# A change to a kernel

A Trainium2 kernel in raw Bass. Each change is traced through the code before it is run; then its result is given, and at the end why.

## The inputs

From the reference program:

~~~python
kernel_name = 'mk_adaln_d1_jaxref_r2_a8e631'
~~~

The reference program's inputs, by name, type and shape:

~~~text
L0_attn_x: float32 [2, 4096, 512]
L0_attn_time_maa_x: float32 [512]
L0_attn_time_maa_wkvrg: float32 [5, 512]
L0_attn_tm_w1: float32 [512, 160]
L0_attn_tm_w2: float32 [5, 32, 512]
L0_attn_time_decay: float32 [512]
L0_attn_td_w1: float32 [512, 64]
L0_attn_td_w2: float32 [64, 512]
L0_attn_time_faaaa: float32 [16, 32]
L0_attn_Wr: float32 [512, 512]
L0_attn_Wk: float32 [512, 512]
L0_attn_Wv: float32 [512, 512]
L0_attn_Wg: float32 [512, 512]
L0_attn_Wo: float32 [512, 512]
L0_attn_ln_w: float32 [512]
L0_attn_ln_b: float32 [512]
L0_ffn_w_gate: float32 [1408, 512]
L0_ffn_w_up: float32 [1408, 512]
L0_ffn_w_down: float32 [512, 1408]
L0_c: float32 [2, 512]
L0_wmod: float32 [512, 3072]
~~~

## The kernel

This version passes the check below. Parts that the changes do not touch are left out, as marked.

~~~python
from contextlib import ExitStack
import concourse.bass as bass
from concourse import mybir
import numpy as np
F32 = mybir.dt.float32
U8 = mybir.dt.uint8
U32 = mybir.dt.uint32
ALU = mybir.AluOpType
ACT = mybir.ActivationFunctionType
AX_X = mybir.AxisListType.X
P = 128
B, T, C = 2, 4096, 512
H, K = 16, 32
G = C // P
HG = P // K
A_RANK, D_RANK = 32, 64
NMIX = 5
TC = 128
NI = T // TC
BT = B * TC
# ... lines 21 to 27 left out
I_FF = 1408
# ... lines 29 to 45 left out
        self.sem = ctx.enter_context(nc.semaphore(name))
# ... lines 47 to 49 left out
def after(eng, signal, chunk, k=None):
# ... lines 51 to 62 left out
def gate_of(dve, row, psum, above, below, step):
    n = 0
    for b in range(B):
        dve.tensor_scalar(above[:, b * C:(b + 1) * C], psum[b][:], 0.0, None, ALU.is_ge).then_inc(step, 1)
        dve.tensor_scalar(below[:, b * C:(b + 1) * C], psum[b][:], 0.0, None, ALU.is_lt).then_inc(step, 1)
    dve.wait_ge(step, 2 * B)
    for b in range(B):
        a, z = above[:, b * C:(b + 1) * C], below[:, b * C:(b + 1) * C]
# ... lines 71 to 74 left out
def attention(nc, x1, x, maa_x, maa, tm_w1, tm_w2, decay, td_w1, td_w2, faaaa, Wr, Wk, Wv, Wg, Wo,
              ln_w, ln_b, c_in, wmod, ident_in, diag_in, pick_in, ni=NI):
    with ExitStack() as ctx:
        ctx.enter_context(nc.allow_non_contiguous_dma(reason="per-channel columns, a few hundred bytes each"))
        def sb(name, shape, dt=F32):
            return ctx.enter_context(nc.sbuf_tensor(name, shape, dt))
        def sig(name, per, step=1):
            return Signal(ctx, nc, name, per, step)
        bank = [ctx.enter_context(nc.psum_tensor(f"bank{i}", [P, 512], F32)) for i in range(8)]
        DELTA, PROJ, SC, XB, YB = bank[0:2], bank[2:4], bank[4:6], bank[6], bank[7]
        w_r, w_k, w_v, w_g, w_o = (sb(n, [P, G, C]) for n in ("w_r", "w_k", "w_v", "w_g", "w_o"))
        w_tm1 = sb("w_tm1", [P, G, NMIX * A_RANK])
        w_tm2 = sb("w_tm2", [P, NMIX, C])
        w_td1 = sb("w_td1", [P, G, D_RANK])
        w_td2 = sb("w_td2", [P, C])
# ... lines 90 to 92 left out
        row_ga = sb("row_ga", [P, B, C])
        row_lnw, row_lnb = sb("row_lnw", [P, C]), sb("row_lnb", [P, C])
# ... lines 95 to 98 left out
        x_tok = sb("x_tok", [P, B, C])
        shared = sb("shared", [P, B, C])
# ... lines 101 to 127 left out
        ytok = xtmp = sb("ytok", [P, B, C])
        ysum, yvar, yrs = sb("ysum", [P, B * H]), sb("yvar", [P, B * H]), sb("yrs", [P, B * H])
        g_tok = sb("g_tok", [P, B, C])
        ynT = sb("ynT", [P, B, G, TC])
        xres = sb("xres", [P, B, C])
        c_t, c_s = sb("c_t", [P, G, B]), sb("c_s", [P, G, B])
        c_b = rT[:].rearrange("p g b t -> p (g b t)").rearrange("p (b g t) -> p b g t", b=B, g=G)
# ... lines 135 to 137 left out
        mod_loaded = ctx.enter_context(nc.semaphore("mod_loaded"))
        zeroed = ctx.enter_context(nc.semaphore("zeroed"))
        c_ready = ctx.enter_context(nc.semaphore("c_ready"))
        cb_ready = ctx.enter_context(nc.semaphore("cb_ready"))
# ... lines 142 to 144 left out
        with nc.Block() as blk:
            @blk.sync
            def _(sp):
                def load(dst, src):
                    sp.dma_start(dst, src).then_inc(loaded, 16)
                    n_loads[0] += 1
                sp.dma_start(kvar[:, 0:2].rearrange("p a g b t -> p (a g b t)").rearrange("p (g n) -> p g n", g=G),
                             wmod[:, 0:C].rearrange("(g p) n -> p g n", p=P)).then_inc(mod_loaded, 16)
                sp.dma_start(kvar[:, 2:4].rearrange("p a g b t -> p (a g b t)").rearrange("p (g n) -> p g n", g=G),
                             wmod[:, C:2 * C].rearrange("(g p) n -> p g n", p=P)).then_inc(mod_loaded, 16)
                sp.dma_start(rcol[:].rearrange("p a b -> p (a b)")[:, 0:G * C].rearrange("p (g n) -> p g n", g=G),
                             wmod[:, 2 * C:3 * C].rearrange("(g p) n -> p g n", p=P)).then_inc(mod_loaded, 16)
                for g in range(G):
                    sp.dma_start(c_t[:, g, :], c_in[:, g * P:(g + 1) * P].rearrange("b p -> p b")).then_inc(mod_loaded, 16)
                for dst, src in ((w_r, Wr), (w_k, Wk), (w_v, Wv), (w_g, Wg), (w_o, Wo), (w_tm1, tm_w1), (w_td1, td_w1)):
                    load(dst[:], src.rearrange("(g p) n -> p g n", p=P))
                sp.wait_ge(zeroed, 1)
# ... lines 162 to 175 left out
                sp.wait_ge(loaded, 16 * n_loads[0])
# ... lines 177 to 187 left out
            def _(act):
                act.wait_ge(mod_loaded, 16 * (3 + G))
                nc.scalar.activation(c_s[:], c_t[:], ACT.Silu).then_inc(c_ready, 1)
            @blk.vector
            def _(dve):
# ... lines 193 to 197 left out
                dve.wait_ge(c_ready, 1)
                for b in range(B):
                    last = nc.vector.tensor_copy(c_b[:, b], c_s[:, :, b:b + 1].to_broadcast([P, G, P]))
                last.then_inc(cb_ready, 1)
                dve.wait_ge(mod_done, 1)
                nc.vector.tensor_copy(col_sa[:].rearrange("p g b -> p (g b)"), bank[0][:, 0:G * B])
                nc.vector.tensor_scalar(col_ca[:].rearrange("p g b -> p (g b)"), bank[0][:, 8:8 + G * B], 1.0, None, ALU.add)
                gate_of(dve, row_ga, bank[1:3], sx[:].rearrange("p g b t -> p (g b t)"), xxx[:].rearrange("p g b t -> p (g b t)"), set_step)
# ... lines 206 to 210 left out
            def _(pe):
                pe.wait_ge(c_ready, 1)
                pe.wait_ge(mod_loaded, 16 * (3 + G))
                for part, src in enumerate((kvar[:, 0:2], kvar[:, 2:4])):
                    w = src.rearrange("p a g b t -> p (a g b t)").rearrange("p (g n) -> p g n", g=G)
                    for g in range(G):
                        for k in range(G):
                            nc.tensor.matmul(bank[0][:, 8 * part + 2 * g:8 * part + 2 * g + 2], w[:, k, g * P:(g + 1) * P],
                                             c_s[:, k, :], start=(k == 0), stop=(k == G - 1))
                pe.wait_ge(cb_ready, 1)
                w = rcol[:].rearrange("p a b -> p (a b)")[:, 0:G * C].rearrange("p (g n) -> p g n", g=G)
                for b in range(B):
                    for k in range(G):
                        last = nc.tensor.matmul(bank[1 + b][:], c_b[:, b, k, :], w[:, k, :], start=(k == 0), stop=(k == G - 1))
# ... lines 225 to 282 left out
        def sp_body(sp, i, do_p, do_w, more):
            c = i - 1
            if do_w:
                after(sp, x1_stored, c - 1)
                sp.dma_start(xres[:], x[:, tok(c), :].rearrange("b t n -> t b n")).then_inc(xres_loaded.sem, 16)
            if do_p and more:
                after(sp, xn_done, i)
                sp.dma_start(x_tok[:], x[:, tok(i + 1), :].rearrange("b t n -> t b n")).then_inc(x_loaded.sem, 16)
            if do_w:
                after(sp, x1_done, c)
                sp.dma_start(x1[:, tok(c), :].rearrange("b t n -> t b n"), xres[:]).then_inc(x1_stored.sem, 16)
# ... lines 294 to 365 left out
        def pe_tm1(pe, c, part):
            after(pe, xxx_done, c)
            after(pe, hT_done, c)
            lo, hi, o = ((0, P, 0), (P, NMIX * A_RANK, BT))[part]
            for k in range(G):
                last = nc.tensor.matmul(PROJ[0][0:hi - lo, o:o + BT], w_tm1[:, k, lo:hi],
# ... lines 372 to 673 left out
        def dve_xn(dve, c):
            after(dve, rstd_done, c)
            after(dve, norm, c - 2, 3)
            for b in range(B):
                last = nc.vector.tensor_scalar(xn[:, b], x_tok[:, b], mv[:, b, 0:1], rstd[:, b:b + 1], ALU.subtract, ALU.mult)
            last.then_inc(xn_done.sem, 1)
        ln_step = sig("ln_step", 2)
        def dve_sx(dve, c):
# ... lines 682 to 685 left out
            nc.vector.tensor_tensor(sx[:].rearrange("p g b t -> p (g b) t"), h0, h1, ALU.subtract).then_inc(sx_done.sem, 1)
# ... lines 687 to 775 left out
        def dve_A(dve, c, n):
# ... lines 777 to 794 left out
            for j, (m, keep, lo, hi) in enumerate(((4, 1, S1, S2), (4, 2, S2, S3), (4, 3, S3, M1), (16, 4, M1, M2), (16, 8, M2, M3), (16, 12, M3, X0))):
                k, r = m - keep, 32 // m
                dst = a.rearrange("p g (r m) -> p g r m", m=m)[:, :, :, keep:]
                src = (sc[:, :, lo:hi] if lo < M1 else scm[:, :, lo - M1:hi - M1]).rearrange("p g (r k) -> p g r k", k=k)
                msk = pick[:, o:o + hi - lo].rearrange("p (r k) -> p r k", k=k).unsqueeze(1).to_broadcast([P, G, r, k])
                settled_then(dve, mod_used, A_step, c, 10 * n + 1 + j)
                nc.vector.copy_predicated(dst, msk, src).then_inc(A_step.sem, 1)
                o += hi - lo
# ... lines 803 to 826 left out
        def dve_norm3(dve, c):
# ... lines 828 to 830 left out
            nc.vector.tensor_tensor(ytok[:], ytok[:], row_lnw[:].unsqueeze(1).to_broadcast([P, B, C]), ALU.mult).then_inc(norm.sem, 1)
            after(dve, norm, c, 5)
            nc.vector.tensor_tensor(ytok[:], ytok[:], row_lnb[:].unsqueeze(1).to_broadcast([P, B, C]), ALU.add).then_inc(nstep.sem, 1)
# ... lines 834 to 867 left out
                dve_g(dve, c)
                dve_norm1(dve, c)
            if do_p:
                dve_mix(dve, i, 2)
                if more:
                    dve_ln(dve, i + 1)
            if do_w:
                dve_norm2(dve, c)
            if do_p:
                dve_ww(dve, i)
                if more:
                    dve_xn(dve, i + 1)
            if do_w:
                dve_norm3(dve, c)
            if do_p:
                dve_mix(dve, i, 3)
                dve_der_w(dve, i)
                dve_mix(dve, i, 4)
                dve_der_r(dve, i)
            if do_w:
                dve_out(dve, c, 0)
                if not do_p:
                    dve_out(dve, c, 1)
        def run(eng, body):
            body(eng, 0, True, False, True)
            body(eng, 1, True, True, ni > 2)
            if ni > 3:
                with eng.Fori(2, ni - 1) as i:
                    body(eng, i, True, True, True)
            if ni > 2:
                body(eng, ni - 1, True, True, False)
            body(eng, ni, False, True, False)
        with nc.Block() as blk:
            @blk.sync
            def _(sp):
                sp.dma_start(x_tok[:], x[:, 0:TC, :].rearrange("b t n -> t b n")).then_inc(x_loaded.sem, 16)
                run(sp, sp_body)
                sp.wait_ge(x1_stored.sem, 16 * ni)
            @blk.tensor
            def _(pe):
                run(pe, pe_body)
            @blk.scalar
            def _(act):
                run(act, act_body)
            @blk.gpsimd
            def _(pool):
                pool_rstd(pool, 0)
                run(pool, pool_body)
            @blk.vector
            def _(dve):
                dve_ln(dve, 0)
                dve_xn(dve, 0)
                run(dve, dve_body)
W_SLICES = [(0, 480), (480, 944), (944, 1408)]
KF = I_FF // P
NBX, NBH = C // NB, I_FF // NB
F16 = mybir.dt.float16
MAGIC = 1.5 * 2.0 ** 22
HEAD = 256.0
def feed_forward(nc, out, x1, w_gate, w_up, w_down, c_in, wmod, ident_in, nt=2 * NI):
    with ExitStack() as ctx:
        ctx.enter_context(nc.allow_non_contiguous_dma(reason="per-channel columns, a few hundred bytes each"))
        def sb(name, shape, dt=F32, stack=ctx):
            return stack.enter_context(nc.sbuf_tensor(name, shape, dt))
        def sig(name, per, step=1):
            return Signal(ctx, nc, name, per, step)
        bank = [ctx.enter_context(nc.psum_tensor(f"fbank{i}", [P, 512], F32)) for i in range(8)]
        gT, uT = sb("gT", [P, 2, G, I_FF], F16), sb("uT", [P, 2, G, I_FF], F16)
        dT = sb("dT", [P, 2, KF, C], F16)
        row_cb, row_sb, row_gb = sb("row_cb", [P, B, C]), sb("row_sb", [P, B, C]), sb("row_gb", [P, B, C])
        ident, ident16 = sb("ident_f", [P, P]), sb("ident16", [P, P], F16)
        undo = sb("undo", [P, 3])
        neg_half = sb("neg_half_f", [P, 1])
        with ExitStack() as tmp:
            def ts(name, shape, dt=F32):
                return sb(name, shape, dt, tmp)
            raw_g, raw_u, raw_d = ts("raw_g", [P, KF, C]), ts("raw_u", [P, KF, C]), ts("raw_d", [P, G, I_FF])
            nbw = KF * NBX
            sc, inv = ts("sc", [P, 3, nbw]), ts("inv", [P, 3, nbw])
            wmax, wall, wpow = ts("wmax", [P, 3]), ts("wall", [P, 3]), ts("wpow", [P, 3])
            qa, qb, qm = ts("qa", [P, 2, I_FF]), ts("qb", [P, 2, I_FF]), ts("qm", [P, 2, I_FF])
            hi, lo = ts("hi", [P, 2, I_FF], F16), ts("lo", [P, 2, I_FF], F16)
            c_t, c_s, c_b = ts("c_tf", [P, G, B]), ts("c_sf", [P, G, B]), ts("c_bf", [P, B, G, P])
            mods = [raw_g[:, 0:G], raw_g[:, G:2 * G], raw_u[:, 0:G]]
            raws = (raw_g, raw_u, raw_d)
            items = [(0, r) for r in range(KF)] + [(1, r) for r in range(KF)] + [(2, r) for r in range(G)]
            raw_loaded = [sig(f"raw_loaded{t}", 1, 16) for t in range(3)]
            small_loaded = sig("small_loaded", 1, 16)
            mod_loaded = [sig(f"modf_loaded{m}", 1, 16) for m in range(3)]
            c_loaded = sig("cf_loaded", 4, 16)
            c_ready, cb_ready = sig("cf_ready", 1), sig("cbf_ready", 1)
            modf_done = sig("modf_done", 2)
            row_step, gate_step = sig("row_step", 3), sig("gate_step", 9)
            scaled = sig("scaled", 9)
            all_max = sig("all_max", 1)
            q_step = sig("q_step", 5)
            row_max = sig("row_max", 4)
            b_done = sig("b_done", 1)
            hi_done = sig("hi_done", 1)
            split_done, wT_done, wT_used = sig("split_done", 1), sig("wT_done", 1), sig("wT_used", 1)
            with nc.Block() as blk:
                @blk.sync
                def _(sp):
                    for g in range(G):
                        sp.dma_start(c_t[:, g, :], c_in[:, g * P:(g + 1) * P].rearrange("b p -> p b")).then_inc(c_loaded.sem, 16)
                    sp.dma_start(ident[:], ident_in).then_inc(small_loaded.sem, 16)
                    sp.dma_start(raw_g[:], w_gate.rearrange("(r p) k -> p r k", p=P)).then_inc(raw_loaded[0].sem, 16)
                    sp.dma_start(raw_u[:], w_up.rearrange("(r p) k -> p r k", p=P)).then_inc(raw_loaded[1].sem, 16)
                    sp.dma_start(raw_d[:], w_down.rearrange("(r p) k -> p r k", p=P)).then_inc(raw_loaded[2].sem, 16)
                    for m in range(3):
                        sp.wait_ge(b_done.sem, KF if m < 2 else 2 * KF)
                        sp.dma_start(mods[m], wmod[:, (3 + m) * C:(4 + m) * C].rearrange("(g p) n -> p g n", p=P)).then_inc(mod_loaded[m].sem, 16)
                @blk.scalar
                def _(act):
                    act.wait_ge(c_loaded.sem, 16 * G)
                    nc.scalar.activation(c_s[:], c_t[:], ACT.Silu).then_inc(c_ready.sem, 1)
                    act.wait_ge(small_loaded.sem, 16)
                    nc.scalar.activation(ident16[:], ident[:], ACT.Copy).then_inc(c_ready.sem, 1)
                    def high(n):
                        t = items[n][0]
                        w = I_FF if t == 2 else C
                        act.wait_ge(b_done.sem, n + 1)
                        if n >= 2:
                            act.wait_ge(wT_done.sem, n - 1)
                        nc.scalar.activation(hi[:, n % 2, 0:w], qb[:, n % 2, 0:w], ACT.Copy).then_inc(hi_done.sem, 1)
                    high(0)
                    for n, (t, r) in enumerate(items):
                        if n + 1 < len(items):
                            high(n + 1)
                        act.wait_ge(wT_done.sem, n + 1)
                        for part in range(2):
                            ps = bank[4 + 2 * (n % 2) + part]
                            if t < 2:
                                dst = (gT, uT)[t][:, part, :, r * P:(r + 1) * P]
                                last = nc.scalar.activation(dst, ps[:, 0:G * P // 2].bitcast(F16).rearrange("p (g n) -> p g n", g=G), ACT.Copy)
                            else:
                                last = nc.scalar.activation(dT[:, part, 0:8, r * P:(r + 1) * P], ps[:].bitcast(F16).rearrange("p (g n) -> p g n", g=8), ACT.Copy)
                                last = nc.scalar.activation(dT[:, part, 8:KF, r * P:(r + 1) * P],
                                                            bank[part][:, 0:192].bitcast(F16).rearrange("p (g n) -> p g n", g=3), ACT.Copy)
                        last.then_inc(wT_used.sem, 1)
                @blk.gpsimd
                def _(pool):
                    nc.gpsimd.memset(neg_half[:], -0.5)
                    pool.wait_ge(scaled.sem, 3)
                    nc.gpsimd.partition_all_reduce(wall[:], wmax[:], P, bass.bass_isa.ReduceOp.max).then_inc(all_max.sem, 1)
                    pool.wait_ge(scaled.sem, 8)
                    def times_scale(n):
                        t, r = items[n]
                        w = I_FF if t == 2 else C
                        nb = w // NB
# ... lines 1018 to 1029 stand in the diff
                        dve.wait_ge(raw_loaded[t].sem, 16)
                        flat = raws[t][:].rearrange("p a b -> p (a b)").rearrange("p (n k) -> p n k", k=NB)
                        nc.vector.tensor_reduce(sc[:, t], flat, AX_X, ALU.max, apply_absolute_value=True).then_inc(row_max.sem, 1)
                    dve.wait_ge(row_max.sem, 3)
                    nc.vector.tensor_scalar(sc[:], sc[:], 1.0 / 6.0, 1e-12, ALU.mult, ALU.max).then_inc(row_max.sem, 1)
                    dve.wait_ge(row_max.sem, 4)
                    for t in range(3):
                        nc.vector.tensor_reduce(wmax[:, t:t + 1], sc[:, t], AX_X, ALU.max).then_inc(scaled.sem, 1)
                    nc.vector.reciprocal(inv[:], sc[:]).then_inc(scaled.sem, 1)
                    dve.wait_ge(all_max.sem, 1)
                    nc.vector.tensor_scalar(wpow[:].bitcast(U32), wall[:].bitcast(U32), 0x7F800000, None, ALU.bitwise_and).then_inc(scaled.sem, 1)
                    dve.wait_ge(scaled.sem, 5)
                    nc.vector.tensor_scalar(undo[:], wpow[:], 1.0 / HEAD, None, ALU.mult).then_inc(scaled.sem, 1)
                    dve.wait_ge(scaled.sem, 6)
                    nc.vector.reciprocal(wpow[:], undo[:]).then_inc(scaled.sem, 1)
                    dve.wait_ge(scaled.sem, 7)
                    for t in range(3):
# ... lines 1047 to 1056 stand in the diff
                        p = n % 2
                        blocks = lambda ap: ap.rearrange("p (n k) -> p n k", k=NB)
                        bc = lambda ap: ap[:, t, r * nb:(r + 1) * nb].unsqueeze(2).to_broadcast([P, nb, NB])
                        a, m = qa[:, p, 0:w], qm[:, p, 0:w]
                        if n >= 2:
                            dve.wait_ge(b_done.sem, n - 1)
                        nc.vector.tensor_tensor(blocks(a), blocks(raws[t][:, r]), bc(inv), ALU.mult).then_inc(q_step.sem, 1)
                        dve.wait_ge(q_step.sem, q_step.at(n, 1))
                        nc.vector.tensor_scalar(m.bitcast(U32), a.bitcast(U32), 0x7F800000, None, ALU.bitwise_and).then_inc(q_step.sem, 1)
                        dve.wait_ge(q_step.sem, q_step.at(n, 2))
                        nc.vector.tensor_scalar(m, m, 1.0, MAGIC, ALU.max, ALU.mult).then_inc(q_step.sem, 1)
                        dve.wait_ge(q_step.sem, q_step.at(n, 3))
# ... lines 1069 to 1078 stand in the diff
                            last.then_inc(cb_ready.sem, 1)
                        if n == 2 * KF + 2:
                            dve.wait_ge(modf_done.sem, 2)
                            for b in range(B):
                                nc.vector.tensor_copy(row_sb[:, b], bank[2 + b][:]).then_inc(row_step.sem, 1)
                        if n == 2 * KF + 3:
# ... lines 1085 to 1092 stand in the diff
                    gate_of(nc.vector, row_gb, bank[2:4], above, below, gate_step.sem)
                @blk.tensor
                def _(pe):
                    pe.wait_ge(c_ready.sem, 2)
                    def mod_rows(m):
                        pe.wait_ge(cb_ready.sem, 1)
                        pe.wait_ge(mod_loaded[m].sem, 16)
                        if m:
                            pe.wait_ge(row_step.sem, 2 * m)
                        for b in range(B):
                            for k in range(G):
                                last = nc.tensor.matmul(bank[2 + b][:], c_b[:, b, k, :], mods[m][:, k, :], start=(k == 0), stop=(k == G - 1))
                            last.then_inc(modf_done.sem, 1)
                    for n, (t, r) in enumerate(items):
                        p = n % 2
                        pe.wait_ge(split_done.sem, n + 1)
                        if t == 2 and r >= 1:
                            pe.wait_ge(wT_used.sem, n)
                        elif n >= 2:
                            pe.wait_ge(wT_used.sem, n - 1)
                        for part, src in enumerate((hi, lo)):
                            for k in range(G if t < 2 else KF):
                                ps = bank[4 + 2 * p + part] if k < 8 else bank[part]
                                o = (k % 8) * P // 2
                                last = nc.tensor.transpose(ps[:, o:o + P // 2].bitcast(F16), src[:, p, k * P:(k + 1) * P], ident16[:])
                        last.then_inc(wT_done.sem, 1)
                        if n >= 2 * KF and n < 2 * KF + 3:
                            mod_rows(n - 2 * KF)
        GU = bank[0:4]
        TR = bank[4:6]
        DN = bank[6:8]
        xl = sb("xl", [P, 2, C])
        stats, mv, ve, rstd = sb("statsf", [P, 2, 6]), sb("mvf", [P, 2, 2]), sb("vef", [P, 2]), sb("rstdf", [P, 2])
        hx, mx = sb("hx", [P, C]), sb("mx", [P, C])
        q16x, q16h = sb("q16x", [P, C], F16), sb("q16h", [P, I_FF], F16)
        sx, ix = sb("sxf", [P, 5, NBX]), sb("ixf", [P, NBX])
        sh, ih = sb("shf", [P, 5, NBH]), sb("ihf", [P, NBH])
        s16x, s16h = sb("s16x", [P, 2, NBX], F16), sb("s16h", [P, 2, NBH], F16)
        xp, hp = sb("xp", [P, 2, 4]), sb("hp", [P, 2, 4])
        xq = sb("xq", [P, 2, C], F16)
        hq = sb("hq", [P, 2, I_FF], F16)
        xqT = sb("xqT", [P, 2, 2, G, P], F16)
        hqT = sb("hqT", [P, 2, KF, P], F16)
        sil = sb("sil", [P, 2, 480])
        h = sb("h", [P, 2, I_FF])
        mh = sb("mh", [P, I_FF])
        xr, tmpo = sb("xr", [P, 2, C]), sb("tmpo", [P, C])
        und = sb("und", [P, 2, 3])
        xl_loaded = [sig(f"xl_loaded{u}", 1, 16) for u in range(2)]
        xr_loaded = [sig(f"xr_loaded{u}", 1, 16) for u in range(2)]
        out_stored = [sig(f"out_stored{u}", 1, 16) for u in range(2)]
        st_done, mv_done, ve_done = sig("st_donef", 1), sig("mv_donef", 1), sig("ve_donef", 1)
        rstd_done = sig("rstd_donef", 1)
        ln_done, mod1, mod2 = sig("ln_donef", 1), sig("mod1f", 1), sig("mod2f", 1)
        xstep, hstep = sig("xstep", 16), sig("hstep", 16)
        xq_done, hq_done = sig("xq_done", 1), sig("hq_done", 1)
        xlow_done, hlow_done = sig("xlow_done", 1), sig("hlow_done", 1)
        xT_done, xT_used = sig("xT_done", 1), sig("xT_used", 1)
        hT_done, hT_used = sig("hTf_done", 3), sig("hTf_used", 3)
        gu_done, sil_done, h_done = sig("gu_done", 3), sig("sil_done", 3), sig("h_done", 3)
        und_done = sig("und_done", 1)
        down_done = sig("down_done", 1)
        scaled_out, out_done = sig("scaled_out", 1), sig("out_donef", 1)
        def two_more(n):
            return not isinstance(n, int) or n + 2 < nt
        def tile_of(j, u):
            return u, bass.ts(j, P)
        def quantise(dve, n, w, src, m, q, s, inv, s16, pw, step, dst, done, freed, q_free):
            nb = w // NB
            blocks = lambda ap: ap.rearrange("p (n k) -> p n k", k=NB)
            bc = lambda ap: ap.unsqueeze(2).to_broadcast([P, nb, NB])
            k = [0]
            def link(ins):
                ins.then_inc(step.sem, 1)
                k[0] += 1
                after(dve, step, n, k[0])
            V = nc.vector
            link(V.tensor_reduce(s[:, 0], blocks(src), AX_X, ALU.max, apply_absolute_value=True))
            link(V.tensor_scalar(s[:, 1], s[:, 0], 1.0 / 6.0, 1e-12, ALU.mult, ALU.max))
            V.tensor_reduce(pw[:, 0:1], s[:, 1], AX_X, ALU.max)
            link(V.reciprocal(inv[:], s[:, 1]))
            link(V.tensor_tensor(blocks(src), blocks(src), bc(inv[:]), ALU.mult))
            V.tensor_scalar(pw[:, 1:2].bitcast(U32), pw[:, 0:1].bitcast(U32), 0x7F800000, None, ALU.bitwise_and)
            link(V.tensor_scalar(m.bitcast(U32), src.bitcast(U32), 0x7F800000, None, ALU.bitwise_and))
            V.tensor_scalar(pw[:, 2:3], pw[:, 1:2], 1.0 / HEAD, None, ALU.mult)
            link(V.tensor_scalar(m, m, 1.0, MAGIC, ALU.max, ALU.mult))
            V.reciprocal(pw[:, 3:4], pw[:, 2:3])
            link(V.tensor_tensor(src, src, m, ALU.add))
            V.tensor_scalar(s[:, 2], s[:, 1], pw[:, 3:4], None, ALU.mult)
            q_free()
            link(V.tensor_tensor(q[:], src, m, ALU.subtract))
            link(V.scalar_tensor_tensor(s[:, 3], s[:, 2], 32769.0, s[:, 2], ALU.mult, ALU.subtract))
            link(V.scalar_tensor_tensor(s[:, 4], s[:, 2], 32769.0, s[:, 3], ALU.mult, ALU.subtract))
            V.tensor_copy(s16[:, 0], s[:, 4])
            link(V.tensor_tensor(s16[:, 1], s[:, 2], s[:, 4], ALU.subtract))
            freed()
            V.tensor_tensor(blocks(dst[:, 0]), blocks(q[:]), bc(s16[:, 0]), ALU.mult).then_inc(done.sem, 1)
            assert k[0] == 11
        def low_part(pool, n, w, q, s16, step, dst, done, freed):
            nb = w // NB
            blocks = lambda ap: ap.rearrange("p (n k) -> p n k", k=NB)
            freed()
            after(pool, step, n)
            nc.gpsimd.tensor_tensor(blocks(dst[:, 1]), blocks(q[:]), s16[:, 1].unsqueeze(2).to_broadcast([P, nb, NB]), ALU.mult).then_inc(done.sem, 1)
        xstep.per = hstep.per = 11
        def sp_body(sp, j, u, n, do_m, do_out, more):
            if more:
                after(sp, ln_done, n)
                b, ts_ = tile_of(j + 1, u)
                sp.dma_start(xl[:, u], x1[b, ts_, :]).then_inc(xl_loaded[u].sem, 16)
            if do_m:
                after(sp, out_stored[u], j - 1)
                b, ts_ = tile_of(j, u)
                sp.dma_start(xr[:, u], x1[b, ts_, :]).then_inc(xr_loaded[u].sem, 16)
            if do_out:
                after(sp, out_done, n - 1)
                jj = j if u else j - 1
                b, ts_ = tile_of(jj, 1 - u)
                sp.dma_start(out[b, ts_, :], xr[:, 1 - u]).then_inc(out_stored[1 - u].sem, 16)
# ... lines 1212 to 1219 left out
        def dve_xq(dve, j, u, n):
            after(dve, mod2, n)
            quantise(dve, n, C, hx[:], mx[:], q16x, sx, ix, s16x, xp[:, u], xstep, xq, xq_done, lambda: after(dve, xT_done, n - 1),
# ... lines 1223 to 1230 left out
        def dve_hq(dve, u, n):
            after(dve, h_done, n)
            quantise(dve, n, I_FF, h[:, u], mh[:], q16h, sh, ih, s16h, hp[:, u], hstep, hq, hq_done, lambda: after(dve, hT_done, n - 1),
# ... lines 1234 to 1256 left out
        def pool_x(pool, u, n):
# ... lines 1258 to 1261 left out
            nc.gpsimd.tensor_scalar(hx[:], xl[:, u], mv[:, u, 0:1], rstd[:, u:u + 1], ALU.subtract, ALU.mult).then_inc(ln_done.sem, 1)
# ... lines 1263 to 1266 left out
        def pool_xlow(pool, n):
            low_part(pool, n, C, q16x, s16x, xstep, xq, xlow_done, lambda: after(pool, xT_done, n - 1))
        def pool_body(pool, j, u, n, do_m, do_out, more):
# ... lines 1270 to 1273 left out
            if do_m:
                low_part(pool, n, I_FF, q16h, s16h, hstep, hq, hlow_done, lambda: after(pool, hT_done, n - 1))
# ... lines 1276 to 1284 left out
        def act_hT(act, m, half):
            for t in ((0, 1), (2,))[half]:
# ... lines 1287 to 1292 left out
                else:
                    last = nc.scalar.activation(hqT[:, :, 8:KF], ps[:, 0:384].bitcast(F16).rearrange("p (a k t) -> p a k t", a=2, k=3), ACT.Copy)
# ... lines 1295 to 1320 left out
        def pe_hT(pe, m, half, xT_before):
# ... lines 1322 to 1324 left out
            for t in ((0, 1), (2,))[half]:
# ... lines 1326 to 1332 left out
                todo = [(t, k) for k in range(8)] if t < 2 else [(a, k) for a in range(2) for k in range(8, KF)]
# ... lines 1334 to 1336 left out
        def pe_body(pe, j, u, n, do_m, do_out, more):
# ... lines 1338 to 1354 left out
            if do_out:
# ... lines 1356 to 1362 left out
                for kks in (range(8), range(8, KF)):
# ... lines 1364 to 1367 left out
                    for a, b_ in ((0, 0), (0, 1), (1, 0)):
                        for kk in kks:
                            last = nc.tensor.matmul(DN[1 - u][:], hqT[:, a, kk, :], dT[:, b_, kk, :], start=(k == 0), stop=(k == 3 * KF - 1))
# ... lines 1371 to 1388 left out
        with nc.Block() as blk:
            @blk.sync
            def _(sp):
                for u in range(2):
                    sp.dma_start(xl[:, u], x1[u, 0:P, :]).then_inc(xl_loaded[u].sem, 16)
                def body(sp, j, u, n, do_m, do_out, more):
                    nj = nt // 2
                    last = isinstance(j, int) and j >= nj - 1
                    sp_body(sp, j, u, n, do_m, do_out, do_m and not last)
                run(sp, body)
                for u in range(2):
                    sp.wait_ge(out_stored[u].sem, 16 * (nt // 2))
# ... lines 1401 to 1422 left out
def adaln_rwkv6_fp4_ffn(nc, x, maa_x, maa, tm_w1, tm_w2, decay, td_w1, td_w2, faaaa, Wr, Wk, Wv, Wg, Wo, ln_w, ln_b,
                        w_gate, w_up, w_down, c_in, wmod, ident_in, diag_in, pick_in, out):
    x1 = nc.dram_tensor("x_after_attention", [B, T, C], F32).ap()
    attention(nc, x1, x, maa_x, maa, tm_w1, tm_w2, decay, td_w1, td_w2, faaaa, Wr, Wk, Wv, Wg, Wo, ln_w, ln_b,
              c_in, wmod, ident_in, diag_in, pick_in)
    feed_forward(nc, out, x1, w_gate, w_up, w_down, c_in, wmod, ident_in)
# ... lines 1429 to 1431 left out
def kernel(**inputs):
# ... lines 1433 to 1438 left out
    for name, a in given.items():
        arrays[f"in_{name}"] = a
        args.append(nc.dram_tensor(f"in_{name}", a.shape, mybir.dt.from_np(a.dtype), kind="ExternalInput").ap())
    args.append(nc.dram_tensor("out", (B, T, C), F32, kind="ExternalOutput").ap())
    adaln_rwkv6_fp4_ffn(nc, *args)
    return _run(nc, [arrays], core_ids=[0]).results[0]["out"]
~~~

## The check

Each version is built for the chip and then run in the instruction-level simulator with its race detector on. The run must end, and the outputs must be finite and agree with the reference within bounds. A version can fail by a data race, a semaphore race, a deadlock, NaN or inf, wrong values, a read of memory that it has not written, or a refusal by the build. The simulator fills memory that was never written with NaN and refuses most reads of bytes that still belong to an earlier tile.

## Change 1, to the kernel above

~~~diff
--- before.py
+++ after.py
@@ -1018,12 +1018,20 @@
                         blocks = lambda ap: ap.rearrange("p (n k) -> p n k", k=NB)
                         pool.wait_ge(q_step.sem, q_step.at(n, 5))
                         if n >= 2:
-                            pool.wait_ge(hi_done.sem, n - 1)
                             pool.wait_ge(split_done.sem, n - 1)
                         nc.gpsimd.tensor_tensor(blocks(qb[:, n % 2, 0:w]), blocks(qa[:, n % 2, 0:w]),
                                                 sc[:, t, r * nb:(r + 1) * nb].unsqueeze(2).to_broadcast([P, nb, NB]), ALU.mult).then_inc(b_done.sem, 1)
+                    def split(n):
+                        w = I_FF if items[n][0] == 2 else C
+                        pool.wait_ge(hi_done.sem, n + 1)
+                        if n >= 2:
+                            pool.wait_ge(wT_done.sem, n - 1)
+                        nc.gpsimd.tensor_tensor(lo[:, n % 2, 0:w], qb[:, n % 2, 0:w], hi[:, n % 2, 0:w], ALU.subtract).then_inc(split_done.sem, 1)
                     for n in range(len(items)):
                         times_scale(n)
+                        if n:
+                            split(n - 1)
+                    split(len(items) - 1)
                 @blk.vector
                 def _(dve):
                     for t in range(3):
@@ -1047,10 +1055,6 @@
                         last = nc.vector.tensor_scalar(sc[:, t], sc[:, t], wpow[:, t:t + 1], None, ALU.mult)
                     last.then_inc(scaled.sem, 1)
                     dve.wait_ge(scaled.sem, 8)
-                    def split(n):
-                        w = I_FF if items[n][0] == 2 else C
-                        dve.wait_ge(hi_done.sem, n + 1)
-                        nc.vector.tensor_tensor(lo[:, n % 2, 0:w], qb[:, n % 2, 0:w], hi[:, n % 2, 0:w], ALU.subtract).then_inc(split_done.sem, 1)
                     for n, (t, r) in enumerate(items):
                         w = I_FF if t == 2 else C
                         nb = w // NB
@@ -1069,10 +1073,6 @@
                         nc.vector.tensor_tensor(a, a, m, ALU.add).then_inc(q_step.sem, 1)
                         dve.wait_ge(q_step.sem, q_step.at(n, 4))
                         nc.vector.tensor_tensor(a, a, m, ALU.subtract).then_inc(q_step.sem, 1)
-                        if n >= 1:
-                            if n >= 3:
-                                dve.wait_ge(wT_done.sem, n - 2)
-                            split(n - 1)
                         if n == 1:
                             for b in range(B):
                                 last = nc.vector.tensor_copy(c_b[:, b], c_s[:, :, b:b + 1].to_broadcast([P, G, P]))
@@ -1085,8 +1085,6 @@
                             dve.wait_ge(modf_done.sem, 4)
                             for b in range(B):
                                 nc.vector.tensor_scalar(row_cb[:, b], bank[2 + b][:], 1.0, None, ALU.add).then_inc(row_step.sem, 1)
-                    dve.wait_ge(wT_done.sem, len(items) - 2)
-                    split(len(items) - 1)
                     dve.wait_ge(modf_done.sem, 6)
                     above = raw_u[:, G:G + B].rearrange("p r n -> p (r n)")
                     below = raw_u[:, G + B:G + 2 * B].rearrange("p r n -> p (r n)")
~~~

### Trace

1. Hunks in order.
   - Pool `times_scale`: drops `pool.wait_ge(hi_done.sem, n - 1)` and keeps the `split_done` wait; this guards qb.
   - Pool gains `split(n)`: reads qb and hi, writes lo, waits on hi_done and wT_done, increments split_done. It is called one item behind `times_scale`, and once after the loop.
   - Vector: the `split` definition goes, with its hi_done wait.
   - Vector loop: the `wT_done >= n - 2` wait and `split(n - 1)` go. They stood just ahead of the `n == 1` block that copies c_s into c_b.
   - Vector tail: `wT_done >= len(items) - 2` and the last split go.

2. Sizes: KF = 1408/128 = 11, so items number 11 + 11 + 4 = 26, n = 0..25. Pool order is ts(0), ts(1), sp(0), ts(2), sp(1), ..., ts(25), sp(24), sp(25).

3. Is qb free when ts(n) writes it without the hi_done wait? For n = 2, split_done >= 1 means sp(0) finished, and sp(0) waited for hi_done >= 1, which is ACT's read of qb slot 0. At n = 25, split_done >= 24 covers sp(23), which waited for hi_done >= 24. Both readers are covered by `pool.wait_ge(split_done.sem, n - 1)`.

4. Does sp(n) see a complete qb and hi? `pool.wait_ge(hi_done.sem, n + 1)` follows ACT's high(n), which waited for b_done >= n + 1, the completion of ts(n). The Trainium skill (GPSIMD engine reference) says consecutive Pool instructions are no barrier between the cores, but here a completion chain stands between them.

5. Is lo free? sp(2) writes slot 0 after wT_done >= 1, the transposes of item 0. sp(25) waits for wT_done >= 24, item 23. Slots 0 and 1 are first written with no earlier reader. PE reads lo after split_done >= n + 1, which holds.

6. Operands: fp32 qb minus fp16 hi into fp16 lo, all in SBUF, so no PSUM operand reaches Pool. `low_part` already uses a Pool tensor_tensor with fp16 operands and output.

7. Can it lock? sp(n) needs high(n), which needs ts(n) and wT_done >= n - 1, from sp(n-2). ts(n+1) needs DVE item n+1, which needs b_done >= n. DVE at n = 24 waits for modf_done 2, from PE after item 22; that needs sp(22), behind ts(23), whose q_step came earlier. At n = 25, modf_done 4 needs sp(23), behind ts(24), whose q_step also precedes. The last group, modf_done 6, needs sp(24), behind ts(25), released before the tail wait. No cycle.

8. qa reuse on Vector: `dve.wait_ge(b_done.sem, n - 1)` before item n covers ts(n-2)'s read. qm is touched by Vector alone, with q_step waits between its steps.

9. What else did the removed Vector waits order? The `n == 1` block runs `nc.vector.tensor_copy(c_b[:, b], c_s[:, :, b:b + 1].to_broadcast([P, G, P]))`. c_s is written by ACT: `nc.scalar.activation(c_s[:], c_t[:], ACT.Silu).then_inc(c_ready.sem, 1)`. Before the change, split(0) at n = 1 waited for hi_done >= 1, raised by ACT's high(0), which follows the Silu on ACT's FIFO. That wait is now gone from Vector.

10. Does another Vector wait reach ACT before that read? The list up to there, all printed: raw_loaded (SP DMAs), row_max 3 and 4 (Vector), all_max 1 (Pool, after scaled 3), scaled 5 to 8 (Vector), q_step at items 0 and 1 (Vector). `b_done` is waited on only for n >= 2. Pool's all_max chain is a memset, scaled 3 and the reduce, without ACT. No `c_ready` wait stands on Vector; only PE has `pe.wait_ge(c_ready.sem, 2)`. Does raw_loaded imply c_loaded? Even landed c_t data does not say that the Silu ran.

11. So ACT's write of c_s and Vector's read are unordered. In likely timing the Silu finishes long before, since three large weight loads precede Vector's work, so values would probably be right; the race detector judges order by semaphores, and no path exists.

12. Remaining: SP's mod loads into raw_g and raw_u wait for b_done 11 and 22, which follow Vector's reads through q_step. The tail's above and below lie in raw_u, whose readers there are Vector's earlier `tensor_reduce` and multiplies, chained through row_max and q_step. PE's c_b read waits on cb_ready. These hold.

13. Weighed: the new Pool path is ordered, and no deadlock or refusal appears. The one fault is the lost cross-engine order on c_s at n = 1, present on every schedule. The forecast is a reported data race on c_s.

Verdict before the run: it fails with a data race (chance of passing: 5 in 100).

### Result

The version failed with a data race.

~~~text
RaceCondition: Single-core race (core 0)
READ(c_sf) without proper synchronization with prior op WRITE(c_sf) which is Activation instruction #4001, but this READ is only synchronized with Activation instructions through #4000.
Prior Instruction I-5109 : ACT Activation wait:S[cf_loaded]>=64 out=[dt.float32@c_sf_set:[[8, 128], [1, 8]]] in=[dt.float32@c_tf_set:[[8, 128], [1, 8]], 0, 1, 0] func=ActivationFunctionType.Silu  update:S[cf_ready]++1
Current Instruction I-5476 : DVE TensorCopy out=[dt.float32@c_bf_set:[[1024, 128], [1, 512]]] in=[dt.float32@c_sf_set:[[8, 128], [2, 4], [0, 128]]] 
~~~

## Trying a fix

Steps 9 to 11 found this: the DVE TensorCopy I-5476 from c_sf into c_bf is the `n == 1` copy, and ACT's Silu I-5109 is instruction #4001, one past the #4000 that DVE has synchronized with. The copy needs a `c_ready` wait.

~~~diff
--- before.py
+++ after.py
@@ -1075,4 +1075,5 @@
                         nc.vector.tensor_tensor(a, a, m, ALU.subtract).then_inc(q_step.sem, 1)
                         if n == 1:
+                            dve.wait_ge(c_ready.sem, 2)
                             for b in range(B):
                                 last = nc.vector.tensor_copy(c_b[:, b], c_s[:, :, b:b + 1].to_broadcast([P, G, P]))
~~~

Both `c_ready` increments come from ACT, the Silu and the `ident16` copy, so a wait for 2 counts both and leaves no uncounted one. Neither depends on Vector or Pool, and PE already waits for 2, so no cycle arises. Only this Vector read used c_s. The risk left is a second lost order that the first report hid, for instance around qb, lo or hi; the chains through `split_done`, `hi_done` and `wT_done` appear complete. Chance of passing: 92 in 100.

The patched version passed the check.

The passing run confirms that a `c_ready` wait orders the `n == 1` copy behind the Silu, and the check found no second fault behind it in the moved `split`; it was not run on a chip. The patch cures the fault and keeps the whole change. A count of 1 would do for `c_s`; 2 also waits for the `ident16` copy, as the removed `hi_done` wait did through `high(0)`. The printed lines show no other place to mend.

## Why change 1 failed

The deciding rule is that a cross-engine read needs a semaphore path from its writer. The Trainium skill's architecture overview says that engines synchronize only through semaphores and calls unsynced concurrent access a real hazard. Before the change, the `hi_done` wait in Vector's `split(0)` gave that path. On a chip the order is equally missing: the Silu likely finishes well before the three large weight loads let Vector reach the copy, so harm is possible but not shown (not run).

The trace in hindsight. The forecast was right, and steps 9 and 10 decided it; both hold. The first run stopped at this race, so it did not test the Pool path of steps 3 to 7 to its end. The patched version ran that path to its end and passed, which agrees with those steps on order and on the absence of a deadlock. Step 11's view that the values would probably be right without the wait remains not run.

To carry over. When a block with its waits moves to another engine, list every later read or write on the old engine that relied on those waits, even of unrelated buffers such as `c_s`, and find another semaphore path from each access on another engine that it must follow.
